# A change to a kernel

A Trainium2 kernel in raw Bass. Each change is traced through the code before it is run; then its result is given, and at the end why.

## The inputs

From the reference program:

~~~python
kernel_name = 'mk_macaron_d1_jaxref_r4_9a4957'
~~~

The reference program's inputs, by name, type and shape:

~~~text
L0_attn_x: float32 [4, 1024, 256]
L0_attn_ln_w: float32 [256]
L0_attn_ln_b: float32 [256]
L0_attn_W_in: float32 [256, 1120]
L0_attn_conv_w: float32 [4, 1, 544]
L0_attn_conv_b: float32 [544]
L0_attn_A_log: float32 [64]
L0_attn_Dp: float32 [64]
L0_attn_dt_bias: float32 [64]
L0_attn_rms_w: float32 [512]
L0_attn_W_out: float32 [512, 256]
L0_ffn_router_w: float32 [8, 256]
L0_ffn_w1: float32 [8, 256, 512]
L0_ffn_w2: float32 [8, 512, 256]
~~~

## The kernel

This version passes the check below. Parts that the changes do not touch are left out, as marked.

~~~python
import math
from contextlib import ExitStack
import concourse.bass as bass
from concourse import mybir
F32, F16 = mybir.dt.float32, mybir.dt.float16
U32, I32 = mybir.dt.uint32, mybir.dt.int32
ALU = mybir.AluOpType
ACT = mybir.ActivationFunctionType
AX = mybir.AxisListType
ds = bass.ds
P = 128
B, T, D = 4, 1024, 256
E, HID = 8, 512
QT = P // B
NT = B * T // P
KD, KH = D // P, HID // P
CAP = B * T + P
NS = 2 * NT + E
WSCALE = 64.0
EPS = 1e-5
DI, DS_, DC, NH = 512, 16, 4, 64
HP = DI // NH
# ... lines 23 to 32 stand in the diff
V_W = [KD, KD, (NB + 1) * DC, NB + 1, NB, NH, NH, NH]
V_OFF = [sum(V_W[:i]) for i in range(len(V_W) + 1)]
RUN = dict.fromkeys(("var", "rstd", "count_ps", "pad", "table", "slots"), 1)
RUN |= dict.fromkeys(("xh", "xh_free", "hi", "lo", "logit_ps", "dm", "ohb", "rank_ps", "scat_free", "ed", "xt_ps", "xt",
                      "slot", "drow_free", "yg_free", "gi"), NT)
RUN |= dict.fromkeys(("turned", "xin_free", "xth", "xth_free", "up", "h_free", "hr", "hq", "hh", "hh_free", "hl", "hl_free",
                      "down", "y_free", "ysb"), NS)
RUN |= {"ohacc": NT + 1, "padded": 16 * E, "scat": 32 * NT // NROW, "xin": 8 * NS, "yst": 8 * NS, "yg": 16 * NT, "xnew": 0}
TABLE_STEPS = 43
class Chain:
    def __init__(self, eng, sem, per_tile, before=0):
        self.eng, self.sem, self.per, self.before = eng, sem, per_tile, before
    def at(self, tile):
        self.base, self.n = tile * self.per + self.before * self.per, 0
    def link(self, ins):
        self.n += 1
        ins.then_inc(self.sem, 1)
        self.eng.wait_ge(self.sem, self.base + self.n)
    def done(self):
        assert self.n == self.per, (self.n, self.per)
def build(nc, a, out):
    with ExitStack() as ctx:
        def sb(name, shape, dt=F32):
            return ctx.enter_context(nc.sbuf_tensor(name, shape, dt))
        def sem(name):
            return ctx.enter_context(nc.semaphore(name))
        banks = [ctx.enter_context(nc.psum_tensor(f"bank{i}", [P, 512], F32)) for i in range(8)]
        X = sb("X", [P, NT * D])
        w1 = {h: sb(f"w1{h}", [P, E * KD * HID], F16) for h in "hl"}
        w2 = {h: sb(f"w2{h}", [P, E * KH * D], F16) for h in "hl"}
        rw = sb("rw", [P, KD * E])
        cst = sb("cst", [P, C_OFF[-1]])
        cst16 = sb("cst16", [P, 3 * P], F16)
        def const(i, n=None):
            return cst[:, C_OFF[i]:C_OFF[i] + (n or C_W[i])]
        ident = const(C_ID)
        ident16, before16, ones16 = (cst16[:, i * P:(i + 1) * P] for i in range(3))
        mv = sb("mv", [P, 2 * NT])
        var = sb("var", [P, NT])
        rstd = sb("rstd", [P, NT])
        mhalf = sb("mhalf", [P, NT])
        disp = nc.dram_tensor("disp", (E * CAP, 2 * D), F16, kind="Internal").ap()
        yrows = nc.dram_tensor("yrows", (NS * P, D), F32, kind="Internal").ap()
        arena = sb("arena", [P, ARENA])
        used = [0]
        def carve(cols, dt=F32, rows=P):
            n = cols * (1 if dt != F16 else 0) or cols // 2
            at, used[0] = used[0], used[0] + n
            assert used[0] <= ARENA, used[0]
            v = arena[0:rows, at:at + n]
            return v if dt == F32 else v.bitcast(dt)
        xh = [carve(D) for p in range(2)]
        drow = [carve(2 * D, F16) for p in range(NROW)]
        xT = [carve(D) for p in range(2)]
# ... lines 87 to 91 left out
        ohb = [sb(f"ohb{p}", [P, E], F16) for p in range(2)]
        ohacc = [sb(f"ohacc{p}", [P, E], F16) for p in range(2)]
        dm = [sb(f"dm{p}", [P, 1]) for p in range(2)]
        ed = [sb(f"ed{p}", [P, 1]) for p in range(2)]
        den = [sb(f"den{p}", [P, 2]) for p in range(2)]
        rk = [sb(f"rk{p}", [P, E]) for p in range(2)]
        junk = sb("junk", [P, 2 * E])
        slotf = [sb(f"slotf{p}", [P, 2]) for p in range(2)]
        sloti = [sb(f"sloti{p}", [P, 2], U32) for p in range(NROW)]
        slots = sb("slots", [P, 2 * NT], U32)
        slotd = sb("slotd", [P, 2 * NT])
        eidx = sb("eidx", [P, 2 * NT])
# ... lines 104 to 110 stand in the diff
        nti = sb("nti", [P, E], I32)
# ... lines 112 to 120 stand in the diff
        xTh = [carve(4 * P, F16) for p in range(2)]
        hr = [carve(HID) for p in range(2)]
        hq = [carve(HID) for p in range(2)]
# ... lines 124 to 129 stand in the diff
        yg = [[sb(f"yg{p}{j}", [P, D]) for j in range(2)] for p in range(2)]
        mv1 = [sb(f"mv1{p}", [P, 2]) for p in range(2)]
        st = [sb(f"st{p}", [P, 6]) for p in range(2)]
# ... lines 133 to 138 stand in the diff
        wdt = sb("wdt", [P, KD * NH])
        wo = sb("wo", [P, NB * D])
        vec = sb("vec", [P, V_OFF[-1]])
        negA = sb("negA", [P, NH])
        xm = sb("xm", [P, D])
        xn = sb("xn", [P, D])
        xnT = [sb(f"xnT{p}", [P, D]) for p in range(2)]
        U = [sb(f"U{p}", [P, (NB + 1) * B * (QT + DC - 1)]) for p in range(2)]
        cv = sb("cv", [P, (NB + 1) * P])
        th = sb("th", [P, (NB + 1) * P])
        bm = sb("bm", [B * DS_, P])
        cm = [sb(f"cm{p}", [B * DS_, P]) for p in range(2)]
        bt = [sb(f"bt{p}", [P, B * DS_]) for p in range(2)]
        cbr = sb("cbr", [P, QT])
        cb = [sb(f"cb{p}", [P, QT]) for p in range(2)]
        xs = [sb(f"xs{p}", [P, DI]) for p in range(2)]
        dtx = [sb(f"dtx{p}", [P, DI]) for p in range(2)]
# ... lines 156 to 161 stand in the diff
        dtxw = sb("dtxw", [P, DI])
        yi = [sb(f"yi{p}", [P, DI]) for p in range(2)]
        y1 = sb("y1", [P, DI])
        y2 = sb("y2", [P, DI])
        tz = sb("tz", [P, DI])
        gz = [sb(f"gz{p}", [P, DI]) for p in range(2)]
        G = sb("G", [P, DI])
        GT = carve(DI)
        xd = carve(DI)
# ... lines 171 to 174 left out
        def S(name):
            if name not in s:
                s[name] = sem(name)
            return s[name]
        def hold(eng, name):
            eng.sem_inc(S(f"held_{name}"), 1)
        def Xk(k):
            return X[:, ds(k * D, D)] if not isinstance(k, int) else X[:, k * D:(k + 1) * D]
        def row(t, k, n):
            return t[:, ds(k * n, n)]
        xv = a["x"].rearrange("b (k t) d -> k b t d", t=QT)
        ov = out.rearrange("b (k t) d -> k b t d", t=QT)
        NCHUNK = E * KD * HID // 2048
        def sync_load(sp):
            sp.dma_start(cst[:, :], a["consts"]).then_inc(S("const_in"), 16)
            sp.dma_start(cst16[:, :], a["consts16"]).then_inc(S("const_in"), 16)
            sp.dma_start(rw[:, :], a["router"].rearrange("(c p) e -> p c e", p=P)).then_inc(S("const_in"), 16)
            for b in range(B):
                sp.dma_start(X[b * QT:(b + 1) * QT, :].rearrange("t (k d) -> t k d", d=D),
                             a["x"][b].rearrange("(k t) d -> t k d", t=QT)).then_inc(S("x_in"), 16)
# ... lines 195 to 197 left out
            for v in views:
                for c in range(NCHUNK):
                    if n >= 2:
                        sp.wait_ge(S("stage_used"), n - 1)
                    for j in range(2):
                        sp.dma_start(stage[n % 2][:, j * 1024:(j + 1) * 1024].rearrange("p (c h) -> p c h", c=v[0].shape[1]),
                                     v[2 * c + j]).then_inc(S(f"stage_in{n % 2}"), 16)
                    n += 1
        def split_weights(dve, act):
            n = 0
            for w in (w1, w2):
                for c in range(NCHUNK):
                    hi, lo = (w[h][:, c * 2048:(c + 1) * 2048] for h in "hl")
                    if act:
                        act.wait_ge(S(f"stage_in{n % 2}"), 32 * (n // 2 + 1))
                        act.activation(hi, stage[n % 2][:, :], ACT.Copy, scale=WSCALE).then_inc(S("high_done"), 1)
                    else:
                        dve.wait_ge(S("high_done"), n + 1)
                        dve.scalar_tensor_tensor(out=lo, in0=stage[n % 2][:, :], scalar=WSCALE, in1=hi,
                                                 op0=ALU.mult, op1=ALU.subtract).then_inc(S("stage_used"), 1)
                    n += 1
        def stats(dve, r):
            ch = Chain(dve, S("stats_chain"), 3, r * NT)
            with dve.Fori(0, NT // 2) as i:
                for p in range(2):
                    k = i * 2 + p
                    ch.at(k)
                    ch.link(dve.bn_stats(st[p][:, :], Xk(k)))
                    hold(dve, "dve")
                    ch.link(dve.bn_aggr(mv1[p][:, :], st[p][:, :]))
                    ch.link(dve.tensor_copy(row(mv, k, 2), mv1[p][:, :]))
                    ch.done()
            v = mv[:, :].rearrange("p (k two) -> p k two", two=2)[:, :, 1]
            dve.tensor_scalar(var[:, :], v, EPS, None, ALU.add).then_inc(S("var"), 1)
# ... lines 232 to 240 stand in the diff
            dve.wait_ge(S("rstd"), 1 + r * RUN["rstd"])
            dve.memset(ohacc[0][:, :], 0.0).then_inc(S("ohacc"), 1)
            dve.wait_ge(S("const_in"), 48)
            if r == 0:
                dve.sem_inc(S("xh_free"), 2)
            def norm(k, p):
                dve.wait_ge(S("xh_free"), k + 1 + r * RUN["xh_free"])
                dve.tensor_scalar(xh[p][:, :], Xk(k), row(mv, k, 2)[:, 0:1], row(rstd, k, 1),
                                  ALU.subtract, ALU.mult).then_inc(S("xh"), 1)
            def low(k, q):
                p = q % 2
                dve.wait_ge(S("hi"), k + 1 + r * RUN["hi"])
                dve.tensor_tensor(drow[q][:, D:2 * D], xh[p][:, :], drow[q][:, 0:D], ALU.subtract)\
                    .then_inc(S("lo"), 1)
            def choose(k, q, more=True):
# ... lines 256 to 259 left out
                hold(dve, "dve")
                ch.link(dve.max(out=mx[p][:, :], in_=lg[p][:, :]))
                dve.tensor_tensor(dm[p][:, :], mx[p][:, 1:2], mx[p][:, 0:1], ALU.subtract).then_inc(S("dm"), 1)
                hold(dve, "dve")
                ch.link(dve.max_index(ix[p][:, :], mx[p][:, :], lg[p][:, :]))
                ch.link(dve.tensor_copy(ixf[p][:, :], ix[p][:, 0:2]))
                for j in range(2):
                    ch.link(dve.tensor_scalar(oh[p][:, j * E:(j + 1) * E], const(C_IOTA), ixf[p][:, j:j + 1], None,
# ... lines 268 to 276 left out
                ch.link(dve.tensor_tensor(rk[p][:, :], banks[4 + p][:, 0:E], const(C_ECAP), ALU.add))
# ... lines 278 to 302 left out
            c2 = Chain(dve, S("table_chain"), TABLE_STEPS, r)
            c2.at(0)
            c2.link(dve.tensor_copy(cnt[:, :], banks[4][:, 0:E]))
            c2.link(dve.tensor_tensor(pade[:, :], cnt[:, :], const(C_ECAP), ALU.add))
            c2.link(dve.tensor_scalar(pade[:, :], pade[:, :], const(C_TRI), None, ALU.add))
# ... lines 308 to 318 left out
            c2.link(dve.tensor_scalar(tcl[:, :], cst[0:1, C_OFF[C_TAB]:C_OFF[C_TAB] + NS], ntf[0:1, E:E + 1], None, ALU.min))
            pv = past[:, :].rearrange("o (t e) -> o t e", e=E)
            c2.link(dve.tensor_tensor(pv, tcl[:, :].unsqueeze(2).to_broadcast([1, NS, E]),
                                      cum[0:1, :].unsqueeze(1).to_broadcast([1, NS, E]), ALU.is_ge))
            c2.link(dve.tensor_reduce(tabf[:, 0:NS], pv, AX.X, ALU.add))
            c2.link(dve.tensor_tensor(pv, pv, skip[0:1, :].unsqueeze(1).to_broadcast([1, NS, E]), ALU.mult))
            c2.link(dve.tensor_reduce(tabf[:, NS:2 * NS], pv, AX.X, ALU.add))
            c2.link(dve.scalar_tensor_tensor(out=tabf[:, NS:2 * NS], in0=tcl[:, :], scalar=float(P),
                                             in1=tabf[:, NS:2 * NS], op0=ALU.mult, op1=ALU.add))
            c2.link(dve.tensor_copy(tabi[:, :], tabf[:, :]))
            dve.sem_inc(S("table"), 1)
            c2.link(dve.tensor_tensor(shift[:, :], cum[:, :], ntf[:, 0:E], ALU.subtract))
            c2.link(dve.scalar_tensor_tensor(out=shift[:, :], in0=shift[:, :], scalar=float(P), in1=const(C_ECAP),
                                             op0=ALU.mult, op1=ALU.subtract))
# ... lines 333 to 337 left out
        def route_act(act, r):
            if r == 0:
                act.sem_inc(S("drow_free"), NROW)
            def rows(k, q):
# ... lines 342 to 344 left out
                act.activation(drow[q][:, 0:D], xh[p][:, :], ACT.Copy).then_inc(S("hi"), 1)
                act.wait_ge(S("xt_ps"), k + 1 + r * RUN["xt_ps"])
                act.activation(xT[p][:, :], banks[p][:, 0:D], ACT.Copy).then_inc(S("xt"), 1)
# ... lines 348 to 351 left out
            def ratio(k, q):
                act.wait_ge(S("dm"), k + 1 + r * RUN["dm"])
                act.activation(ed[q % 2][:, :], dm[q % 2][:, :], ACT.Exp).then_inc(S("ed"), 1)
            def step(i, q):
                k = i * NROW + q
                rows(k + 1, (q + 1) % NROW)
                ratio(k, q)
                used(k + 1)
            rows(0, 0)
# ... lines 361 to 396 left out
        def route_pool(pool, r):
# ... lines 398 to 403 left out
            def send(i, q):
# ... lines 405 to 407 left out
                hold(pool, "pool")
# ... lines 409 to 412 left out
                    sent(i, q - 2)
                elif not isinstance(i, int):
                    sent(i - 1, q + 2)
            for q in range(NROW):
                send(0, q)
            with pool.Fori(1, NT // NROW) as i:
                for q in range(NROW):
                    send(i, q)
# ... lines 421 to 427 stand in the diff
        def experts_sync(sp, r):
            sp.wait_ge(S("padded"), 16 * E + r * RUN["padded"])
            sp.wait_ge(S("table"), 1 + r * RUN["table"])
            if r == 0:
                sp.sem_inc(S("xin_free"), 2)
            with sp.Fori(0, NS // 2) as i:
                for p in range(2):
                    t = i * 2 + p
                    at = sp.value_load(tabi[0:1, ds(t + NS, 1)], min_val=0, max_val=E * CAP - P)
                    sp.wait_ge(S("xin_free"), t + 1 + r * RUN["xin_free"])
                    sp.dma_start(xin[p][:, :], disp[ds(at, P), :]).then_inc(S(f"xin_{p}"), 16)
        def experts_store(pool, r):
            with pool.Fori(0, NS // 2) as i:
                for p in range(2):
                    t = i * 2 + p
                    pool.wait_ge(S("ysb"), t + 1 + r * RUN["ysb"])
                    pool.dma_start(yrows[ds(t * P, P), :], ysb[p][:, :]).then_inc(S(f"yst_{p}"), 16)
        def experts_pe(pe, r):
            pe.wait_ge(S("table"), 1 + r * RUN["table"])
            def turn(i, p, t):
                pe.wait_ge(S(f"xin_{p}"), i * 16 + 16 + r * RUN["xin"])
                pe.wait_ge(S("xth_free"), t + 1 + r * RUN["xth_free"])
                for c in range(4):
                    m = pe.transpose(banks[p].bitcast(F16)[:, c * P:(c + 1) * P], xin[p][:, c * P:(c + 1) * P], ident16)
# ... lines 452 to 465 left out
            def down(p, t, e):
                pe.wait_ge(S("hl"), t + 1 + r * RUN["hl"])
                pe.wait_ge(S("y_free"), t + 1 + r * RUN["y_free"])
                o = banks[4 + p][:, 0:D]
                for c in range(KH):
                    hi, lo = hh[p][:, c * P:(c + 1) * P], hl[p][:, c * P:(c + 1) * P]
                    for n, (x, w) in enumerate(((hi, "h"), (hi, "l"), (lo, "h"))):
                        mm = pe.matmul(o, x, w2[w][:, ds(e * (KH * D) + c * D, D)],
# ... lines 474 to 480 left out
            with pe.Fori(0, NS // 2 - 1) as i:
# ... lines 482 to 488 left out
            e0, e1 = expert(NS - 2), expert(NS - 1)
            up(1, NS - 1, e1)
            down(0, NS - 2, e0)
            down(1, NS - 1, e1)
        def experts_act(act, r):
            def relu(p, t):
                act.wait_ge(S("up"), t + 1 + r * RUN["up"])
                act.wait_ge(S("hl_free"), t + 1 + r * RUN["hl_free"])
                act.activation(hr[p][:, :], banks[2 + p][:, :], ACT.Relu, scale=1.0 / WSCALE).then_inc(S("hr"), 1)
# ... lines 498 to 501 left out
            def yout(p, t, i):
                act.wait_ge(S("down"), t + 1 + r * RUN["down"])
                act.sem_inc(S("hh_free"), 1)
                if not isinstance(i, int) or i:
                    act.wait_ge(S(f"yst_{p}"), i * 16 + r * RUN["yst"])
                act.activation(ysb[p][:, :], banks[4 + p][:, 0:D], ACT.Copy).then_inc(S("ysb"), 1)
# ... lines 508 to 520 left out
            with act.Fori(1, NS // 2 - 1) as i:
                pair(i)
            relu(1, NS - 1)
            yout(0, NS - 2, NS // 2 - 1)
            yout(1, NS - 1, NS // 2 - 1)
        def experts_dve(dve, r):
            def take(p, t):
                dve.wait_ge(S("turned"), t + 1 + r * RUN["turned"])
                dve.sem_inc(S("xin_free"), 1)
                dve.tensor_copy(xTh[p][:, :], banks[p].bitcast(F16)[:, 0:4 * P]).then_inc(S("xth"), 1)
            def low(p, t):
# ... lines 532 to 536 left out
                dve.tensor_tensor(hl[p][:, :], hq[p][:, :], hh[p][:, :], ALU.subtract).then_inc(S("hl"), 1)
# ... lines 538 to 542 left out
            with dve.Fori(0, NS // 2 - 1) as i:
# ... lines 544 to 547 left out
            low(1, NS - 1)
        def combine_pool(pool, r):
            for p in range(2):
                pool.wait_ge(S(f"yst_{p}"), 16 * (NS // 2) + r * RUN["yst"])
            pool.wait_ge(S("slots"), 1 + r * RUN["slots"])
            with pool.Fori(0, NT // 2) as i:
                for p in range(2):
                    k = i * 2 + p
                    pool.wait_ge(S("yg_free"), k + 1 + r * RUN["yg_free"])
                    hold(pool, "pool")
                    pool.tensor_copy(gi[p][:, :], row(slots, k, 2)).then_inc(S("gi"), 1)
                    pool.wait_ge(S("gi"), k + 1 + r * RUN["gi"])
                    hold(pool, "pool")
# ... lines 561 to 575 left out
            return vec[:, V_OFF[i] + j:V_OFF[i] + j + (n or V_W[i])]
        def heads(ap, n):
            return ap.unsqueeze(2).to_broadcast([ap.shape[0], NH, n])
        def by_head(ap):
            return ap.rearrange("p (h e) -> p h e", h=NH)
        def taps(p, lo, n):
            return U[p][:, :].rearrange("p (j b t) -> p j b t", b=B, t=QT + DC - 1)[:, :, :, lo:lo + n]
        def mamba_load(sp):
            for t, name in ((wz, "wz"), (wx, "wx"), (wbc, "wbc"), (wdt, "wdt"), (wo, "wo")):
                sp.dma_start(t[:, :].rearrange("p (c n) -> p c n", n=a[name].shape[1]),
                             a[name].rearrange("(c p) n -> p c n", p=P)).then_inc(S("m_in"), 16)
            sp.dma_start(vec[:, :], a["vectors"]).then_inc(S("m_in"), 16)
        def pipeline(eng, turn):
            turn(-2, "A")
            turn(-1, "AB")
            turn(0, "ABC")
            turn(1, "ABCD")
            with eng.Fori(1, NT // 2 - 1) as n:
                turn(n * 2, "ABCD", 0)
                turn(n * 2 + 1, "ABCD", 1)
            turn(NT - 2, "BCD")
            turn(NT - 1, "CD")
            turn(NT, "D")
        def after(eng, name, count):
            if not isinstance(count, int) or count > 0:
                eng.wait_ge(S(name), count)
# ... lines 602 to 608 stand in the diff
            dve.tensor_scalar(negA[:, :], vc(V_AL), A_LOG_MAX, None, ALU.min).then_inc(S("m_alog"), 1)
            dve.wait_ge(S("m_expA"), 1)
# ... lines 611 to 617 stand in the diff
            def combine(k, p):
                ca.at(k)
                dve.wait_ge(S(f"yg_{p}"), k * 16 + (32 - 16 * p))
                for j in range(2):
                    ca.link(dve.scalar_tensor_tensor(out=Xk(k), in0=yg[p][j][:, :], scalar=wts[:, ds(k * 2 + j, 1)],
                                                     in1=Xk(k), op0=ALU.mult, op1=ALU.add))
                dve.sem_inc(S("yg_free"), 1)
                ca.link(dve.bn_stats(ma[:, 0:6], Xk(k)))
                hold(dve, "dve")
                ca.link(dve.bn_aggr(ma[:, 6:8], ma[:, 0:6]))
                dve.tensor_scalar(ma[:, 8:9], ma[:, 7:8], EPS, None, ALU.add).then_inc(S("m_va"), 1)
            def norm(k, p):
                dve.wait_ge(S("m_ra"), k + 1)
                ca.link(dve.tensor_scalar(xm[:, :], Xk(k), ma[:, 6:7], ma[:, 9:10], ALU.subtract, ALU.mult))
                ca.link(dve.bn_stats(mb[:, 0:6], xm[:, :]))
                hold(dve, "dve")
                ca.link(dve.bn_aggr(mb[:, 6:8], mb[:, 0:6]))
                dve.tensor_scalar(mb[:, 8:9], mb[:, 7:8], EPS, None, ALU.add).then_inc(S("m_vb"), 1)
            def norm2(k, p):
# ... lines 637 to 639 left out
                dve.tensor_scalar(xn[:, :], xm[:, :], mb[:, 6:7], mb[:, 9:10], ALU.subtract, ALU.mult)\
                    .then_inc(S("m_xn"), 1)
            def dt_in(k, p):
                dve.wait_ge(S("m_dtp"), k + 1)
                dve.tensor_tensor(v, banks[0][:, 2 * P:2 * P + NH], vc(V_DTB), ALU.add).then_inc(S("m_v"), 1)
# ... lines 645 to 647 left out
            def dt_out(k, p):
                cb_.at(k)
                dve.wait_ge(S("m_e"), k + 1)
                cb_.link(dve.tensor_scalar(den_, e_, 2.0, None, ALU.add))
                cb_.link(dve.reciprocal(den_, den_))
                cb_.link(dve.tensor_tensor(s_, e_, den_, ALU.mult))
                cb_.link(dve.tensor_tensor(s2, s_, s_, ALU.mult))
                cb_.link(dve.tensor_scalar(q, s2, 1.0 / 15, None, ALU.mult))
                for c in (13, 11, 9, 7, 5, 3):
                    cb_.link(dve.scalar_tensor_tensor(out=q, in0=q, scalar=1.0 / c, in1=s2, op0=ALU.add, op1=ALU.mult))
                cb_.link(dve.scalar_tensor_tensor(out=l, in0=q, scalar=1.0, in1=s_, op0=ALU.add, op1=ALU.mult))
                cb_.link(dve.tensor_scalar(v, v, 0.0, None, ALU.max))
# ... lines 660 to 666 stand in the diff
                dve.wait_ge(S("m_U"), k + 1)
                dve.wait_ge(S("m_hist"), k + 1)
                for c in range(DC):
                    for j in range(NB + 1):
                        o = cv[:, j * P:(j + 1) * P].rearrange("p (b t) -> p b t", t=QT)
                        u = taps(p, c, QT)[:, j]
                        if c == 0:
                            m = dve.tensor_scalar(o, u, vc(V_CW, j * DC, 1), vc(V_CB, j, 1), ALU.mult, ALU.add)
# ... lines 675 to 679 left out
            def silu(k, p):
# ... lines 681 to 685 left out
                dve.tensor_tensor(bm[:, :], th[0:n, NB * P:], const(C_HALF)[0:n, :], ALU.mult).then_inc(S("m_g"), 1)
                dve.tensor_tensor(cm[p][:, :], th[n:2 * n, NB * P:], const(C_HALF)[n:2 * n, :], ALU.mult)\
                    .then_inc(S("m_g"), 1)
            def cbs(k, p):
# ... lines 690 to 692 left out
                dve.tensor_tensor(cb[p][:, :], cbr[:, :], const(C_QM), ALU.mult).then_inc(S("m_cb"), 1)
# ... lines 694 to 701 left out
            def carried(k, p):
                dve.wait_ge(S("m_ee"), k + 1)
                dve.tensor_tensor(by_head(dtxw[:, :]), by_head(dtx[p][:, :]), heads(ee[:, NH:2 * NH], HP), ALU.mult)\
                    .then_inc(S("m_dtxw"), 1)
                dve.wait_ge(S("m_inter"), k + 1)
                dve.tensor_tensor(by_head(yi[p][:, :]), by_head(banks[7][:, :]), heads(ee[:, 0:NH], HP), ALU.mult)\
                    .then_inc(S("m_yi"), 1)
            def state(k, p):
                dve.wait_ge(S("m_sp"), k + 1)
                dve.wait_ge(S("m_Hd"), k + 1)
                dve.tensor_tensor(Hs[:, :], Hs[:, :], banks[7][0:B * DS_, :], ALU.add).then_inc(S("m_state"), 1)
# ... lines 713 to 720 stand in the diff
                dve.wait_ge(S("m_t1"), k + 1)
                cd.link(dve.tensor_tensor(yi[p][:, :], yi[p][:, :], xd[:, :], ALU.add))
                dve.tensor_tensor(G[:, :], yi[p][:, :], gz[p][:, :], ALU.mult).then_inc(S("m_G"), 1)
            def finish(k, p):
                dve.wait_ge(S("m_o"), k + 1)
                dve.wait_ge(S("m_rr"), k + 1)
                cd.link(dve.scalar_tensor_tensor(out=Xk(k), in0=banks[5][:, 0:D], scalar=mss[:, 2:3], in1=Xk(k),
                                                 op0=ALU.mult, op1=ALU.add))
                dve.sem_inc(S("m_x"), 1)
                cd.done()
            def turn(i, parts, odd=None):
# ... lines 732 to 738 left out
                if "D" in parts:
# ... lines 740 to 752 left out
                if "D" in parts:
                    finish(i - 1, 1 - p)
                if "A" in parts:
                    dt_in(i + 2, p)
                if "B" in parts:
                    silu(i + 1, 1 - p)
                if "A" in parts:
                    dt_out(i + 2, p)
                if "B" in parts:
                    cbs(i + 1, 1 - p)
            pipeline(dve, turn)
        def mamba_pool(pool):
            pool.wait_ge(S("m_in"), 16 * 6)
            pool.wait_ge(S("slots"), 1)
            for p in range(2):
                pool.wait_ge(S(f"yst_{p}"), 16 * (NS // 2))
            pool.memset(taps(1, QT, DC - 1), 0.0).then_inc(S("m_hist_set"), 1)
            pool.sem_inc(S("yg_free"), 2)
            def gather(k, p):
                pool.wait_ge(S("yg_free"), k + 1)
                hold(pool, "pool")
                pool.tensor_copy(gi[p][:, :], row(slots, k, 2)).then_inc(S("gi"), 1)
                pool.wait_ge(S("gi"), k + 1)
                hold(pool, "pool")
# ... lines 777 to 780 left out
            def power(sem_in, sem_out, ap_in, ap_out, k):
                pool.wait_ge(S(sem_in), k + 1)
                hold(pool, "pool")
                pool.tensor_tensor(ap_out, ap_in, mhalf[:, 0:1], ALU.pow).then_inc(S(sem_out), 1)
            def history(k, p):
                pool.wait_ge(S("m_U"), k) if not isinstance(k, int) or k else pool.wait_ge(S("m_hist_set"), 1)
                after(pool, "m_tap", (k - 1) * NTAP)
                hold(pool, "pool")
# ... lines 789 to 805 stand in the diff
                pool.tensor_tensor(by_head(Hs[:, :]), by_head(Hs[:, :]), heads(dd[:, :], HP), ALU.mult)\
                    .then_inc(S("m_Hd"), 1)
            def skip_path(k, p):
                after(pool, "m_G", k)
                hold(pool, "pool")
                pool.tensor_tensor(by_head(xd[:, :]), by_head(xs[p][:, :]), heads(vc(V_DP), HP), ALU.mult)\
                    .then_inc(S("m_xd"), 1)
            def add_moved(k, p):
                pool.wait_ge(S("m_xd"), k + 1)
                pool.wait_ge(S("m_y2"), k * (16 * NMOVE) + 16 * NMOVE)
                hold(pool, "pool")
                pool.tensor_tensor(xd[:, :], xd[:, :], y2[:, :], ALU.add).then_inc(S("m_t1"), 1)
            def rms(k, p):
                pool.wait_ge(S("m_ss"), k + 1)
                hold(pool, "pool")
# ... lines 821 to 823 left out
            def turn(i, parts, odd=None):
# ... lines 825 to 828 left out
                if "D" in parts:
                    skip_path(i - 1, 1 - p)
                if "C" in parts:
                    state(i, p)
                if "A" in parts:
                    power("m_va", "m_ra", ma[:, 8:9], ma[:, 9:10], i + 2)
                if "D" in parts:
                    add_moved(i - 1, 1 - p)
                if "A" in parts:
# ... lines 838 to 845 stand in the diff
            def move(k):
                after(sp, "m_t1", k)
                for j in range(4):
                    if j % 2 == 0:
                        sp.wait_ge(S("m_y1"), k * 2 + (j // 2 + 1))
# ... lines 851 to 856 stand in the diff
        def mamba_act(act):
            act.wait_ge(S("m_in"), 16 * 6)
            act.wait_ge(S("m_alog"), 1)
            act.activation(negA[:, :], negA[:, :], ACT.Exp).then_inc(S("m_expA"), 1)
            def normed(k, p):
                act.wait_ge(S("m_xT"), k + 1)
                for c in range(KD):
                    m = act.activation(xnT[p][:, c * P:(c + 1) * P], banks[0][:, c * P:(c + 1) * P], ACT.Identity,
                                       scale=vc(V_LNW, c, 1), bias=vc(V_LNB, c, 1))
                m.then_inc(S("m_xnT"), 1)
            def channels(k, p):
                act.wait_ge(S("m_up"), k + 1)
                act.activation(taps(p, DC - 1, QT)[:, 0:NB], banks[1][:, :].rearrange("p (j b t) -> p j b t", b=B, t=QT),
                               ACT.Copy).then_inc(S("m_U1"), 1)
                act.activation(taps(p, DC - 1, QT)[:, NB], banks[2][:, 0:P].rearrange("p (b t) -> p b t", t=QT),
                               ACT.Copy).then_inc(S("m_U"), 1)
            def out_of_heads(k, p, g):
                after(act, "m_y2", k * (16 * NMOVE))
                act.wait_ge(S("m_intra"), k * 2 + (g + 1))
                for n in range(2):
                    for x in range(2):
                        j = 2 * g + x
                        o = y1[j * QT:(j + 1) * QT, :].rearrange("t (b r e) -> t r b e", b=B, e=HP)
                        u = banks[6 + n][j * QT:(j + 1) * QT, :].rearrange("t (r x b e) -> t r x b e", x=2, b=B, e=HP)
                        m = act.activation(o[:, n * 8:(n + 1) * 8], u[:, :, x], ACT.Copy)
                m.then_inc(S("m_y1"), 1)
            def turn(i, parts, odd=None):
                p = parity(i, odd)
                if "C" in parts:
                    act.wait_ge(S("m_ep"), i + 1)
                    act.activation(ee[:, :], banks[0][:, 0:2 * NH], ACT.Exp)
# ... lines 888 to 894 stand in the diff
                            for b in range(B):
                                m = act.activation(bd.rearrange("p (h b e) -> p h b e", b=B, e=HP)[:, :, b, :],
                                                   by_head(dtx[p][:, :]), ACT.Copy, scale=const(C_BM)[:, b:b + 1])
                            m.then_inc(S("m_bd"), 1)
                if "D" in parts:
                    act.wait_ge(S("m_G"), i)
                    act.activation(tz[:, :], G[:, :], ACT.Square, accum_out=mss[:, 0:1]).then_inc(S("m_ss"), 1)
                    act.wait_ge(S("m_GTp"), i)
                    for j in range(NB):
                        m = act.activation(GT[:, j * P:(j + 1) * P], banks[1][:, j * P:(j + 1) * P], ACT.Copy,
                                           scale=vc(V_RMS, j, 1))
                    m.then_inc(S("m_GT"), 1)
                if "C" in parts:
                    act.wait_ge(S("m_z"), i + 1)
                    after(act, "m_ss", i)
                    act.activation(tz[:, :], banks[3][:, :], ACT.Tanh, scale=0.5).then_inc(S("m_tz"), 1)
# ... lines 911 to 916 left out
                if "B" in parts:
                    act.wait_ge(S("m_tap"), (i + 2) * NTAP)
                    act.activation(th[:, :], cv[:, :], ACT.Tanh, scale=0.5).then_inc(S("m_th"), 1)
                if "A" in parts:
                    act.wait_ge(S("m_nab"), i + 3)
                    act.activation(dv[:, 2 * NH:3 * NH], dv[:, NH:2 * NH], ACT.Exp).then_inc(S("m_e"), 1)
                if "C" in parts:
                    out_of_heads(i, p, 1)
                if "B" in parts:
                    act.wait_ge(S("m_xsp"), i + 2)
                    after(act, "m_xd", i)
                    act.activation(xs[1 - p][:, :], banks[4][:, :], ACT.Copy, scale=0.5).then_inc(S("m_xs"), 1)
# ... lines 929 to 934 stand in the diff
                    ww = w[:, c * n + lo:c * n + lo + (n if tokens_first else P)]
                    m = pe.matmul(o, x if tokens_first else ww, ww if tokens_first else x, start=c == 0, stop=c == KD - 1)
                return m
            def gate_in(k, p):
                after(pe, "m_gz", k)
                proj(banks[3][:, :], wz, DI, 0, p, True).then_inc(S("m_z"), 1)
            def sums(k, p):
                pe.wait_ge(S("m_a"), k + 1)
                if not (isinstance(k, int) and k == NT - 1):
                    pe.wait_ge(S("m_v"), k + 2)
                pe.matmul(banks[0][:, 0:NH], const(C_INC), a_[p][:, :], start=True, stop=True)
                pe.matmul(banks[0][:, NH:2 * NH], const(C_GT), a_[p][:, :], start=True, stop=True)
                pe.matmul(banks[0][0:B * DS_, 2 * NH:3 * NH], const(C_BLK), a_[p][:, :], start=True, stop=True)\
                    .then_inc(S("m_ep"), 1)
            def inter(k, p):
                pe.wait_ge(S("m_state"), k + 1)
                after(pe, "m_y1", k * 2)
# ... lines 952 to 966 stand in the diff
                pe.matmul(banks[7][0:B * DS_, :], bt[p][:, :], dtxw[:, :], start=True, stop=True).then_inc(S("m_sp"), 1)
            def intra(k, p, g):
                if g == 0:
# ... lines 970 to 976 stand in the diff
                    n, c = r // 8, r % 8
                    m = pe.matmul(banks[6 + n][2 * g * QT:2 * (g + 1) * QT, c * 64:(c + 1) * 64], mv_[:, g, r], bv[:, g, r],
                                  start=True, stop=True)
                m.then_inc(S("m_intra"), 1)
            def turned_gate(k, p):
                pe.wait_ge(S("m_G"), k + 1)
                if not (isinstance(k, int) and k >= NT - 2):
                    pe.wait_ge(S("m_U1"), k + 3)
# ... lines 985 to 987 left out
            def project_out(k, p):
                pe.wait_ge(S("m_GT"), k + 1)
                if not (isinstance(k, int) and k == NT - 1):
                    pe.wait_ge(S("m_L"), k * 4 + 8)
                for j in range(NB):
                    m = pe.matmul(banks[5][:, 0:D], GT[:, j * P:(j + 1) * P], wo[:, j * D:(j + 1) * D],
                                  start=j == 0, stop=j == NB - 1)
                m.then_inc(S("m_o"), 1)
            def turned_norm(k, p):
                pe.wait_ge(S("m_xn"), k + 1)
                after(pe, "m_ee", k - 1)
# ... lines 999 to 1001 left out
            def project_in(k, p):
                pe.wait_ge(S("m_xnT"), k + 1)
                proj(banks[0][:, 2 * P:2 * P + NH], wdt, NH, 0, p, True).then_inc(S("m_dtp"), 1)
                after(pe, "m_cb", k - 1)
                proj(banks[2][:, 0:P], wbc, P, 0, p, False)
                after(pe, "m_GT", k - 3)
# ... lines 1008 to 1010 left out
            def turned_channels(k, p):
                pe.wait_ge(S("m_g"), k * 2 + 2)
                after(pe, "m_L", k * 4)
# ... lines 1014 to 1021 left out
            def turn(i, parts, odd=None):
# ... lines 1023 to 1029 left out
                if "D" in parts:
# ... lines 1031 to 1033 left out
                if "D" in parts:
# ... lines 1035 to 1046 left out
        def store_out(sp, r):
            for g in range(4):
                n = NT // 4
                sp.wait_ge(S("xnew"), 2 * n * (g + 1))
                for b in range(B):
                    sp.dma_start(out[b].rearrange("(k t) d -> t k d", t=QT)[:, g * n:(g + 1) * n, :],
                                 X[b * QT:(b + 1) * QT, g * n * D:(g + 1) * n * D].rearrange("t (k d) -> t k d", d=D))\
                        .then_inc(S("stored"), 16)
            sp.wait_ge(S("stored"), 16 * B * 4)
        block = ctx.enter_context(nc.Block())
        @block.sync
        def _(sp):
            sync_load(sp)
            mamba_load(sp)
            experts_sync(sp, 0)
            mamba_sync(sp)
            experts_sync(sp, 1)
            store_out(sp, 1)
# ... lines 1065 to 1101 left out
def constants():
    import numpy as np
    p = np.arange(P)[:, None]
    q = np.arange(P)[None, :]
    same = p // QT == q // QT
    parts = {
        C_ID: p == q,
        C_INC: same & (p <= q),
        C_GT: same & (p > q),
        C_BLK: p // QT == (np.arange(B * DS_)[None, :] // DS_),
        C_HALF: 0.5 * (p % (B * DS_) // DS_ == q // QT),
        C_QM: p % QT <= np.arange(QT)[None, :],
        C_BM: p // QT == np.arange(B)[None, :],
        C_IOTA: np.broadcast_to(np.arange(E)[None, :], (P, E)),
        C_ECAP: np.broadcast_to(CAP * np.arange(E)[None, :], (P, E)),
        C_TRI: p,
        C_TAB: np.broadcast_to(np.arange(NS)[None, :], (P, NS)),
# ... lines 1119 to 1131 stand in the diff
    cbias = g["attn_conv_b"][channels].reshape(NB + 1, P).T
    rows = [np.broadcast_to(g[n], (P, NH)) for n in ("attn_dt_bias", "attn_Dp", "attn_A_log")]
    vectors = np.concatenate([g["attn_ln_w"].reshape(KD, P).T, g["attn_ln_b"].reshape(KD, P).T, cw, cbias,
                              g["attn_rms_w"].reshape(NB, P).T] + rows, axis=1)
    arrays = {
        "x": g["attn_x"], "router": g["ffn_router_w"].T, "w1": g["ffn_w1"], "w2": g["ffn_w2"],
# ... lines 1138 to 1144 stand in the diff
    a = {k: nc.dram_tensor(f"in_{k}", v.shape, mybir.dt.from_np(v.dtype), kind="ExternalInput").ap()
         for k, v in arrays.items()}
    out = nc.dram_tensor("out", (B, T, D), F32, kind="ExternalOutput").ap()
    build(nc, a, out)
    r = run_bass_kernel_spmd(nc, [{f"in_{k}": v for k, v in arrays.items()}], core_ids=[0])
    return r.results[0]["out"]
~~~

## The check

Each version is built for the chip and then run in the instruction-level simulator with its race detector on. The run must end, and the outputs must be finite and agree with the reference within bounds. A version can fail by a data race, a semaphore race, a deadlock, NaN or inf, wrong values, a read of memory that it has not written, or a refusal by the build. The simulator fills memory that was never written with NaN and refuses most reads of bytes that still belong to an earlier tile.

## Change 1, to the kernel above

~~~diff
--- before.py
+++ after.py
@@ -23,10 +23,12 @@
 NB = DI // P
 C_ID, C_INC, C_GT, C_BLK, C_HALF, C_QM, C_BM, C_IOTA, C_ECAP, C_TRI, C_TAB = range(11)
 NROW = 4
-ARENA = 8 * 1024
+ARENA = 9 * 1024
 CLAMP = -110.0
 DOWN = 2.0 ** -20
 A_LOG_MAX = 88.0
+ASCALE = 128.0
+TG = 8
 C_W = [P, P, P, B * DS_, P, QT, B, E, E, 1, NS]
 C_OFF = [sum(C_W[:i]) for i in range(len(C_W) + 1)]
 V_LNW, V_LNB, V_CW, V_CB, V_RMS, V_DTB, V_DP, V_AL = range(8)
@@ -104,7 +106,6 @@
         eadd = sb("eadd", [P, 2 * NT])
         shift = sb("shift", [P, E])
         wts = sb("wts", [P, 2 * NT])
-        zrow = sb("zrow", [P, 2 * D], F16)
         cnt = sb("cnt", [P, E])
         pade = sb("pade", [P, E])
         padi = sb("padi", [P, E], U32)
@@ -112,9 +113,6 @@
         ntf = sb("ntf", [P, 2 * E])
         cum = sb("cum", [P, E])
         skip = sb("skip", [P, E])
-        tcl = sb("tcl", [1, NS])
-        past = sb("past", [1, NS * E])
-        tabf = sb("tabf", [1, 2 * NS])
         tabi = sb("tabi", [1, 2 * NS], I32)
         route_end = used[0]
         xin = [carve(2 * D, F16) for p in range(2)]
@@ -124,6 +122,10 @@
         hh = [carve(HID, F16) for p in range(2)]
         hl = [carve(HID, F16) for p in range(2)]
         ysb = [carve(D) for p in range(2)]
+        tcl = carve(NS, rows=1)
+        past = carve(NS * E, rows=1)
+        tabf = carve(2 * NS, rows=1)
+        zrow = carve(2 * D, F16)
         used[0] = route_end
         stage = [carve(2048) for p in range(2)]
         gi = [sb(f"gi{p}", [P, 2], U32) for p in range(2)]
@@ -133,6 +135,7 @@
         used[0] = 0
         R = [carve(NH * QT) for p in range(2)]
         bd = carve(NH * B * HP)
+        upto = carve(QT * P, F16)
         wz = sb("wz", [P, KD * DI])
         wx = sb("wx", [P, KD * DI])
         wbc = sb("wbc", [P, KD * P])
@@ -156,6 +159,7 @@
         dv = sb("dv", [P, 8 * NH])
         dt_ = [sb(f"dt{p}", [P, NH]) for p in range(2)]
         a_ = [sb(f"a{p}", [P, NH]) for p in range(2)]
+        a16 = [sb(f"a16{p}", [P, 2 * NH], F16) for p in range(2)]
         ee = sb("ee", [P, 2 * NH])
         dd = sb("dd", [B * DS_, NH])
         Hs = sb("Hs", [B * DS_, DI])
@@ -232,9 +236,9 @@
         def pool_rstd(pool, r):
             if r == 0:
                 pool.memset(mhalf[:, :], -0.5).then_inc(S("mhalf_set"), 1)
-                pool.memset(zrow[:, :], 0.0).then_inc(S("zrow_set"), 1)
             pool.wait_ge(S("mhalf_set"), 1)
             pool.wait_ge(S("var"), 1 + r * RUN["var"])
+            pool.memset(zrow[:, :], 0.0).then_inc(S("zrow_set"), 1)
             pool.tensor_tensor(rstd[:, :], var[:, :], mhalf[:, :], ALU.pow).then_inc(S("rstd"), 1)
         def route_dve(dve, r):
             ch = Chain(dve, S("route_chain"), 14, r * NT)
@@ -421,7 +425,7 @@
             for q in (NROW - 2, NROW - 1):
                 sent(NT // NROW - 1, q)
             pool.wait_ge(S("pad"), 1 + r * RUN["pad"])
-            pool.wait_ge(S("zrow_set"), 1)
+            pool.wait_ge(S("zrow_set"), 1 + r)
             for e in range(E):
                 pool.indirect_dma_start(disp, bass.IndirectOffsetOnAxis(ap=padi[:, e:e + 1], axis=0),
                                         zrow[:, :], None).then_inc(S("padded"), 16)
@@ -602,7 +606,6 @@
         def parity(i, odd):
             return (i if odd is None else odd) % 2
         NTAP = DC * (NB + 1)
-        GRP = NH // 4 * QT
         def mamba_dve(dve):
             dve.wait_ge(S("m_in"), 16 * 6)
             dve.memset(Hs[:, :], 0.0).then_inc(S("m_state"), 1)
@@ -611,7 +614,7 @@
             dve.tensor_scalar(negA[:, :], negA[:, :], -1.0, None, ALU.mult).then_inc(S("m_negA"), 1)
             dve.wait_ge(S("m_negA"), 1)
             ca = Chain(dve, S("m_chain_a"), 8)
-            cb_ = Chain(dve, S("m_chain_b"), 15)
+            cb_ = Chain(dve, S("m_chain_b"), 17)
             ce = Chain(dve, S("m_chain_e"), 3)
             cd = Chain(dve, S("m_chain_d"), 2)
             v, nab, e_, den_, s_, s2, q, l = (dv[:, n * NH:(n + 1) * NH] for n in range(8))
@@ -660,7 +663,10 @@
                 cb_.link(dve.scalar_tensor_tensor(out=dt_[p][:, :], in0=l, scalar=2.0, in1=v, op0=ALU.mult, op1=ALU.add))
                 cb_.link(dve.scalar_tensor_tensor(out=a_[p][:, :], in0=dt_[p][:, :], scalar=DOWN, in1=negA[:, :],
                                                   op0=ALU.mult, op1=ALU.mult))
-                dve.tensor_scalar(a_[p][:, :], a_[p][:, :], CLAMP * DOWN, 1.0 / DOWN, ALU.max, ALU.mult)\
+                cb_.link(dve.tensor_scalar(a_[p][:, :], a_[p][:, :], CLAMP * DOWN, 1.0 / DOWN, ALU.max, ALU.mult))
+                high, rest = a16[p][:, 0:NH], a16[p][:, NH:2 * NH]
+                cb_.link(dve.tensor_scalar(high, a_[p][:, :], ASCALE, None, ALU.mult))
+                dve.scalar_tensor_tensor(out=rest, in0=a_[p][:, :], scalar=ASCALE, in1=high, op0=ALU.mult, op1=ALU.subtract)\
                     .then_inc(S("m_a"), 1)
                 cb_.done()
             def conv(k, p):
@@ -713,8 +719,8 @@
             def decays(k, p, lo):
                 for g in (lo, lo + 1):
                     dve.wait_ge(S("m_L"), k * 4 + (g + 1))
-                    u = R[p][:, g * GRP:(g + 1) * GRP].rearrange("p (h t) -> p h t", t=QT)
-                    dve.tensor_tensor(u, u, cb[p][:, :].unsqueeze(1).to_broadcast([P, NH // 4, QT]), ALU.mult)\
+                    u = R[p].rearrange("p (h t) -> p h t", t=QT)[:, :, g * TG:(g + 1) * TG]
+                    dve.tensor_tensor(u, u, cb[p][:, g * TG:(g + 1) * TG].unsqueeze(1).to_broadcast([P, NH, TG]), ALU.mult)\
                         .then_inc(S("m_M"), 1)
             def gate(k, p):
                 cd.at(k)
@@ -789,17 +795,6 @@
                 for j in range(NB + 1):
                     m = pool.tensor_copy(taps(p, 0, DC - 1)[:, j], taps(1 - p, QT, DC - 1)[:, j])
                 m.then_inc(S("m_hist"), 1)
-            def exponents(k, p):
-                pool.wait_ge(S("m_a"), k + 1)
-                after(pool, "m_intra", (k - 1) * 2)
-                hold(pool, "pool")
-                for g in range(4):
-                    n = NH // 8
-                    pairs = a_[p][:, (g // 2) * (NH // 2):(g // 2 + 1) * (NH // 2)].rearrange("p (x r) -> p r x", x=2)
-                    pool.tensor_tensor(R[p][:, g * GRP:(g + 1) * GRP].rearrange("p (r x t) -> p r x t", x=2, t=QT),
-                                       pairs[:, g % 2 * n:(g % 2 + 1) * n].unsqueeze(3).to_broadcast([P, n, 2, QT]),
-                                       const(C_QM).unsqueeze(1).unsqueeze(1).to_broadcast([P, n, 2, QT]), ALU.mult)\
-                        .then_inc(S("m_R"), 1)
             def state(k, p):
                 pool.wait_ge(S("m_yi"), k + 1)
                 hold(pool, "pool")
@@ -838,8 +833,6 @@
                     power("m_vb", "m_rb", mb[:, 8:9], mb[:, 9:10], i + 2)
                 if "D" in parts:
                     rms(i - 1, 1 - p)
-                if "B" in parts:
-                    exponents(i + 1, 1 - p)
             pipeline(pool, turn)
         NMOVE = B * 4
         def mamba_sync(sp):
@@ -851,6 +844,9 @@
                     for b in range(B):
                         sp.dma_start(y2[b * QT:(b + 1) * QT, j * P:(j + 1) * P], y1[j * QT:(j + 1) * QT, b * P:(b + 1) * P])\
                             .then_inc(S("m_y2"), 16)
+            for p in range(2):
+                sp.wait_ge(S(f"yst_{p}"), 16 * (NS // 2))
+            sp.dma_start(upto[:, :], a["upto"]).then_inc(S("m_upto"), 16)
             move(0)
             with sp.Fori(1, NT) as k:
                 move(k)
@@ -888,7 +884,11 @@
                     act.activation(dd[:, :], banks[0][0:B * DS_, 2 * NH:3 * NH], ACT.Exp).then_inc(S("m_ee"), 1)
                     for g in range(4):
                         act.wait_ge(S("m_Lp"), i * 4 + (g + 1))
-                        act.activation(R[p][:, g * GRP:(g + 1) * GRP], banks[4 + g % 2][:, :], ACT.Exp).then_inc(S("m_L"), 1)
+                        if g == 0:
+                            after(act, "m_intra", (i - 1) * 2)
+                        act.activation(R[p].rearrange("p (h t) -> p t h", t=QT)[:, g * TG:(g + 1) * TG, :],
+                                       banks[4 + g % 2][:, :].rearrange("p (t h) -> p t h", h=NH), ACT.Exp, scale=1.0 / ASCALE)\
+                            .then_inc(S("m_L"), 1)
                         if g == 1:
                             act.wait_ge(S("m_dtx"), i + 1)
                             after(act, "m_intra", i * 2)
@@ -929,6 +929,7 @@
             pipeline(act, turn)
         def mamba_pe(pe):
             pe.wait_ge(S("m_in"), 16 * 6)
+            pe.wait_ge(S("m_upto"), 16)
             def proj(o, w, n, lo, xp, tokens_first):
                 for c in range(KD):
                     x = xnT[xp][:, c * P:(c + 1) * P]
@@ -952,15 +953,18 @@
                 pe.matmul(banks[7][:, :], cm[p][:, :], Hs[:, :], start=True, stop=True).then_inc(S("m_inter"), 1)
             def decays(k, p, gs):
                 for g in gs:
-                    pe.wait_ge(S("m_R"), k * 4 + (g + 1))
                     if g >= 2:
                         pe.wait_ge(S("m_L"), k * 4 + (g - 1))
                     elif g == 0:
                         pe.wait_ge(S("m_xs"), k + 1)
                     else:
                         after(pe, "m_x", k - 1)
-                    pe.matmul(banks[4 + g % 2][:, :], const(C_GT), R[p][:, g * GRP:(g + 1) * GRP], start=True, stop=True)\
-                        .then_inc(S("m_Lp"), 1)
+                    pairs = a16[p].rearrange("p (n g x r) -> p n g r x", n=2, g=2, x=2)
+                    for t in range(g * TG, (g + 1) * TG):
+                        o = banks[4 + g % 2][:, (t - g * TG) * NH:(t - g * TG + 1) * NH]
+                        for n in range(2):
+                            m = pe.matmul(o, upto[:, t * P:(t + 1) * P], pairs[:, n], start=n == 0, stop=n == 1)
+                    m.then_inc(S("m_Lp"), 1)
             def state(k, p):
                 pe.wait_ge(S("m_yi"), k + 1)
                 pe.wait_ge(S("m_dtxw"), k + 1)
@@ -970,7 +974,7 @@
                     pe.wait_ge(S("m_bd"), k + 1)
                     pe.wait_ge(S("m_state"), k + 2)
                     after(pe, "m_y1", k * 2)
-                pe.wait_ge(S("m_M"), k * 4 + (2 * g + 2))
+                pe.wait_ge(S("m_M"), k * 4 + 4)
                 mv_ = R[p].rearrange("p (g r c) -> p g r c", g=2, c=2 * QT)
                 bv = bd.rearrange("p (g x r c) -> p g r x c", g=2, x=2, c=B * HP)
                 for r in range(NH // 4):
@@ -1119,13 +1123,16 @@
     }
     c32 = np.concatenate([np.asarray(parts[i], np.float32) for i in range(len(C_W))], axis=1)
     c16 = np.concatenate([p == q, p < q, np.ones((P, P), bool)], axis=1).astype(np.float16)
-    return np.ascontiguousarray(c32), c16
+    s_, t = np.arange(P)[None, None, :], np.arange(QT)[None, :, None]
+    r_ = np.arange(P)[:, None, None]
+    upto = (r_ // QT == s_ // QT) & (r_ > s_) & (r_ % QT <= t)
+    return np.ascontiguousarray(c32), c16, upto.reshape(P, QT * P).astype(np.float16)
 def kernel(**inputs):
     import numpy as np
     import concourse.bacc as bacc
     from concourse.bass_utils import run_bass_kernel_spmd
     g = {k.replace("L0_", ""): np.asarray(v) for k, v in inputs.items()}
-    c32, c16 = constants()
+    c32, c16, upto = constants()
     W = g["attn_W_in"]
     channels = np.concatenate([np.arange(DI), DI + np.arange(2 * DS_).reshape(2, 1, DS_).repeat(B, 1).ravel()])
     cw = g["attn_conv_w"][:, 0, channels].reshape(DC, NB + 1, P).transpose(2, 1, 0).reshape(P, -1)
@@ -1138,7 +1145,7 @@
         "wz": W[:, 0:DI], "wx": W[:, DI:2 * DI],
         "wbc": W[:, 2 * DI:][:, np.arange(2 * DS_).reshape(2, 1, DS_).repeat(B, 1).ravel()],
         "wdt": W[:, -NH:], "wo": g["attn_W_out"], "vectors": vectors,
-        "consts": c32, "consts16": c16,
+        "consts": c32, "consts16": c16, "upto": upto,
     }
     arrays = {k: np.ascontiguousarray(v) for k, v in arrays.items()}
     nc = bacc.Bacc("TRN2", target_bir_lowering=False, num_devices=1)
~~~

### Trace

**Step 1. Hunks.**
- `ARENA` becomes 9216 words; `ASCALE` and `TG` are new.
- `zrow`, `tcl`, `past`, `tabf` move from `sb` to `carve`, after `ysb`.
- `upto` is carved after `bd`; `a16` is a new F16 pair.
- The `zrow` memset moves after the `var` wait and runs in both rounds; its wait becomes `1 + r`.
- `cb_` grows to 17 links; `dt_out` writes `a16`.
- DVE `decays` slices R by time rather than by head.
- Pool `exponents` and `m_R` go.
- `mamba_sync` loads `upto`; PE waits `m_upto`.
- ACT writes R from banks 4 and 5 and waits `m_intra`.
- PE `decays` becomes 16 small matmuls per group.
- `intra` waits `k * 4 + 4`.
- `constants` and the input list gain `upto`.

**Step 2. Arena sums.** The mamba layout is R 2×2048 = 4096, `bd` 64·4·8 = 2048 (to 6144), `upto` 32·128/2 = 2048 (to 8192), GT to 8704, `xd` to 9216. `assert used[0] <= ARENA` holds with equality. Lines 171-174 are left out. The names `ma`, `mb`, `mss` and `s` need a definition somewhere and are not otherwise printed; no carve is shown there.

In the route layout the printed carves reach 512 + 1024 + 512 = 2048, plus whatever 87-91 carve. The expert carves add 4608 up to the end of `ysb`; then come 72 + 576 + 144 + 256 = 1048. That is 7704 plus the unseen part. Separate SBUF grows by 4096 + 512 − 1024 − 3168 = 416 bytes, which is small.

**Step 3. Does `stage` hit the moved tiles?** `stage` covers 4096 words from `route_end`. `xin` 512, `xTh` 512, `hr` 1024, `hq` 1024, `hh` 512 and `hl` 512 make exactly 4096. `ysb`, `tcl` and `zrow` lie beyond it. No overlap.

**Step 4. Does `upto` overwrite live bytes?** With `route_end` 2048 it covers `ysb`, `tcl`, `past`, `tabf` and `zrow`. The SP queue first waits `padded` 16·8 (the zrow DMAs have landed) and `table` 1. `dve.sem_inc(S("table"), 1)` follows the linked `tabi` copy, the last reader of `tabf`. SP then waits `yst_p` at 16·36 = 576 each, which is every `ysb` store. The load is safe. PE's first read follows `pe.wait_ge(S("m_upto"), 16)`, met by a single DMA's 16. No cycle arises: the `yst` stores come from Pool's earlier expert phase.

**Step 5. Round 1 reuse.** Pool's memset of `zrow` lands in `upto`. It waits `var` at 2, which DVE posts after the whole mamba phase. DVE `decays(31)` waited `m_L` 128, ACT posted that after `m_Lp` 128, and PE posts `m_Lp` on the final matmul. All `upto` reads are finished. `zrow_set` reaches 1 in round 0 and 2 in round 1, matching `1 + r`. DVE's `tcl` writes come later still on the same DVE path.

**Step 6. The chain count.** The links in `dt_out` are add, reciprocal, mult, mult, mult (5), six Horner steps (11), l (12), max (13), dt (14), a (15), clamp (16), high (17). The last operation reads `high` after its link and increments `m_a`. The count agrees with 17.

Range: 110·128 = 14080 fits F16. The rest is at most 4, with error about 2^-10, so about 2^-17 after the scale. Accurate enough.

**Step 7. Mathematics.** The old product was the sum over r in the same 32-row block as s with r > s and r%32 ≤ t of a. `upto[r, t, s]` holds exactly that mask, reshaped so that column block t is a [r, s] stationary operand.

Head order: the old R position was half·32 + r·2 + x for head half·32 + x·16 + r. The new `"p (n g x r) -> p n g r x"` yields g, r, x in the same order. ACT reads (t h) and writes R at h·32 + t, so `mv_` in `intra` keeps its meaning. Eight times times 64 heads make 512 columns, one bank. Masked entries become exp(0) = 1 and are multiplied by `cb`, masked by `C_QM`.

**Step 8. PSUM flags.** Each t runs n=0 with start, then n=1. The Trainium skill's PSUM page says start clears bits over the whole bank but not data. The next t's start therefore clears the finished columns' bits harmlessly, since no group is left open. Bank reuse: g=2 waits `m_L` 4k+1, g=3 waits 4k+2, as needed for ACT's reads of banks 4 and 5.

**Step 9. `a16` hazards.** Write before read: m_xs(k) precedes PE's g=0 group, and it descends from `m_g` of `silu(k)` in DVE turn k−1, after `dt_out(k)` in turn k−2. So the removed `m_R` wait is replaced, even without using `sums`, which also waits `m_a`. Overwrite: `dt_out(i+2)` comes at the end of DVE turn i. The printed tail after `finish` holds no `decays` call, so both halves, waiting `m_L` through 4i+4, precede it. PE's reads have ended.

**Step 10. R reuse.** ACT at i waits `(i - 1) * 2` of `m_intra`: i=2 needs 2, i=31 needs 60, so `intra(i−2)` is complete. i=0 and 1 skip it. The first ACT write follows `m_Lp`, hence `m_upto`, hence the end of the expert phase. ACT's group g+1 and DVE's group g interleave in bytes but share none.

**Step 11. Can `m_M` 4k+4 deadlock?** Every head now spans four groups, so `intra` at g=0 needs all four. ACT issues all four exponentials before `out_of_heads`, and `bd` before that; its `m_intra` waits ahead of `out_of_heads` concern k−1 and k−2. DVE's `decays` wait only `m_L`. The danger would be PE issuing `intra(k, 0)` ahead of `decays` for g=2,3. Those call lines (1023-1046) are left out, so this stays unresolved; no printed line shows such an order.

**Step 12. Lost ordering from Pool.** Besides R, `m_R` ordered Pool before PE. `history(k)` reads the tail of `U[1-p]`, later rewritten by `channels(k+1)`. That still descends from Pool's `m_rb(k+1)` power. The printed Pool tail has no `history` after the powers, so it lies earlier in the queue. Covered as far as printed.

**Step 13. Legality.** F16 by F16 matmul into F32 PSUM, with a three-free-dimension moving operand of 64 columns; `intra` likewise mixes a flat output with a multi-dimension operand. `a16[p].rearrange` is called on a tensor handle; the language shows `tensor.rearrange`.

**Step 14. Weighing.** No printed line yields a fault. The riskiest new access is the `upto` load over `ysb` and `zrow`, closed by the `padded` and `yst` waits. The residual doubt is PE's unseen call order in step 11. The forecast is a pass.

Verdict before the run: it passes the check (chance of passing: 80 in 100).

### Result

The version passed the check. It also gave the right result on a Trainium2 chip.

## Why change 1 passed

A near version failed with a data race:

~~~text
RaceCondition: Single-core race (core 0)
WRITE(arena) without proper synchronization with prior op WRITE(arena) which is Pool instruction #6, but this WRITE is only synchronized with Pool instructions through #4. The current op is SDMA packets on HWDGE queue of SP (qSPDynamicHW) engines 0,1,2,3,4,5,6,7,8,9,10,11,12,13,14,15 (#29 on engine 0).
Prior Instruction I-1058 :  PL Memset wait:S[var]>=1 out=[dt.float16@arena_set+14896:[[18432, 128], [1, 512]]] mode=Const constant=0  update:S[zrow_set]++1
[cut]
~~~

From that version to this one:

~~~diff
--- before.py
+++ after.py
@@ -590,5 +590,4 @@
                              a[name].rearrange("(c p) n -> p c n", p=P)).then_inc(S("m_in"), 16)
             sp.dma_start(vec[:, :], a["vectors"]).then_inc(S("m_in"), 16)
-            sp.dma_start(upto[:, :], a["upto"]).then_inc(S("m_in"), 16)
         def pipeline(eng, turn):
             turn(-2, "A")
@@ -609,5 +608,5 @@
         NTAP = DC * (NB + 1)
         def mamba_dve(dve):
-            dve.wait_ge(S("m_in"), 16 * 7)
+            dve.wait_ge(S("m_in"), 16 * 6)
             dve.memset(Hs[:, :], 0.0).then_inc(S("m_state"), 1)
             dve.tensor_scalar(negA[:, :], vc(V_AL), A_LOG_MAX, None, ALU.min).then_inc(S("m_alog"), 1)
@@ -770,5 +769,5 @@
             pipeline(dve, turn)
         def mamba_pool(pool):
-            pool.wait_ge(S("m_in"), 16 * 7)
+            pool.wait_ge(S("m_in"), 16 * 6)
             pool.wait_ge(S("slots"), 1)
             for p in range(2):
@@ -846,9 +845,12 @@
                         sp.dma_start(y2[b * QT:(b + 1) * QT, j * P:(j + 1) * P], y1[j * QT:(j + 1) * QT, b * P:(b + 1) * P])\
                             .then_inc(S("m_y2"), 16)
+            for p in range(2):
+                sp.wait_ge(S(f"yst_{p}"), 16 * (NS // 2))
+            sp.dma_start(upto[:, :], a["upto"]).then_inc(S("m_upto"), 16)
             move(0)
             with sp.Fori(1, NT) as k:
                 move(k)
         def mamba_act(act):
-            act.wait_ge(S("m_in"), 16 * 7)
+            act.wait_ge(S("m_in"), 16 * 6)
             act.wait_ge(S("m_alog"), 1)
             act.activation(negA[:, :], negA[:, :], ACT.Exp).then_inc(S("m_expA"), 1)
@@ -927,5 +929,6 @@
             pipeline(act, turn)
         def mamba_pe(pe):
-            pe.wait_ge(S("m_in"), 16 * 7)
+            pe.wait_ge(S("m_in"), 16 * 6)
+            pe.wait_ge(S("m_upto"), 16)
             def proj(o, w, n, lo, xp, tokens_first):
                 for c in range(KD):
~~~

The version holds because the load of `upto` is ordered after every earlier user of the arena bytes it covers. Those columns follow `bd` in the mamba layout. In the route and expert layout the same words hold late carves, `zrow` among them.

`mamba_sync` now issues `sp.dma_start(upto[:, :], a["upto"])` after `experts_sync(sp, 0)`, which waits `padded` at 16·8 = 128 and `table` at 1, and after `sp.wait_ge(S(f"yst_{p}"), 16 * (NS // 2))`, 576 for each p. The `padded` wait means the DMAs that read `zrow`, and the memset before them, are done. The `yst` waits cover the `ysb` stores. PE then reads only after `pe.wait_ge(S("m_upto"), 16)`.

The near version issued the load inside `mamba_load`, which SP runs before `experts_sync`, and counted it in `m_in`. Its message names the pair: the Pool Memset that waits `S[var]>=1` and updates `zrow_set`, against SP's DMA write to `arena`, synchronized with Pool only through #4 while the memset is #6. The rule, from the message: an engine's write and a DMA write issued by another engine to the same bytes need a semaphore path between them. SP's program order supplies one only once those waits stand ahead of the load.

The trace in hindsight. The forecast was right. Step 4 decided it: it names `padded`, `table` and `yst` as the waits ahead of the load, exactly what the near version lacked. Its 36 trips and 576 recount correctly, and step 6's 17 links agree.

Step 12 holds: the lines of Pool's `turn` between `add_moved` and its end stand in the diff, and no `history` call is among them, so it lies earlier in the queue.

Steps 2 and 4 left the carves of lines 87-91 open. The message settles them: the Memset's offset of 14896 F16 elements is word 7448, which is 2048 + 4608 + 72 + 576 + 144, so `route_end` is exactly 2048. Step 9 rests partly on unseen DVE turn lines, and step 11 on PE's unseen call order. The pass settles those doubts for the simulator, and the chip run gave the right result.

To carry over. When a buffer is moved into a shared arena under a second layout, list every earlier user of those bytes and check that the queue issuing the new load has waited on each one's completion before the load, not merely before its first reader.
